# A change to a kernel

A Trainium2 kernel in raw Bass. Each change is traced through the code before it is run; then its result is given, and at the end why.

## The inputs

From the reference program:

~~~python
kernel_name = 'mk_hybrid_d1_jaxref_r8_7ec2b7'
~~~

The reference program's inputs, by name, type and shape:

~~~text
L0_attn_a_x: float32 [16, 512, 128]
L0_attn_a_W_qkv: float32 [384, 128]
L0_attn_a_b_qkv: float32 [384]
L0_attn_a_W_out: float32 [128, 128]
L0_attn_a_b_out: float32 [128]
L0_attn_a_W_gate: float32 [128, 128]
L0_attn_a_b_gate: float32 [128]
L0_attn_a_scale_gain: float32 [11, 16]
L0_attn_a_W_qscale: float32 [11, 8]
L0_attn_a_identity_bypass: float32 [16]
L0_attn_b_A: float32 [128, 128]
L0_attn_b_B: float32 [128, 128]
L0_attn_b_C: float32 [128, 128]
L0_attn_b_gamma: float32 [128]
L0_attn_b_beta: float32 [128]
L0_ffn_Wg: float32 [8, 128]
L0_ffn_W1: float32 [8, 128, 512]
L0_ffn_b1: float32 [8, 512]
L0_ffn_W2: float32 [8, 512, 128]
L0_ffn_b2: float32 [8, 128]
~~~

## The kernel

This version passes the check below. Parts that the changes do not touch are left out, as marked.

~~~python
from collections import namedtuple
from contextlib import ExitStack
import numpy as np
import concourse.bass as bass
from concourse import mybir
F32 = mybir.dt.float32
F32R = mybir.dt.float32r
I32 = mybir.dt.int32
ACT = mybir.ActivationFunctionType
ALU = mybir.AluOpType
X_AXIS = mybir.AxisListType.X
ds = bass.ds
P = 128
NB, NT, D, H, NS, NE, NH = 16, 512, 128, 16, 11, 8, 512
# ... lines 15 to 17 left out
CT = 32
CW = CT * NB
TPC = CW // P
CHUNKS = NT // CT
GROUPS = 4
GT = TILES // GROUPS
# ... lines 24 to 29 left out
HC = NH // P
RING = 6
EPS = 1e-5
D4 = [0.4829629131445341, 0.8365163037378079, 0.2241438680420134, -0.1294095225512604]
POW = [1 << m for m in range(9)]
TRI = [3 << m for m in range(8)]
PAD = 96 * NB
C_ID, C_UP, C_BLK, C_SEL = 0, 128, 256, 384
# ... lines 38 to 61 left out
class Steps:
    def __init__(self, eng, sem):
        self.eng, self.sem, self.base, self.n = eng, sem, 0, 0
    def enter(self, start, i, per):
        self.base, self.n = i * per + start, 0
    def leave(self, total):
        self.base, self.n = 0, total
    def done(self, ins):
        ins.then_inc(self.sem, 1)
        self.n += 1
    def wait(self):
        self.eng.wait_ge(self.sem, self.base + self.n)
def active(i):
    last = CT * (i + 1) - 1
    g0 = [m for m in range(8) if POW[m] <= last]
    g1 = [m for m in range(8) if TRI[m] <= last]
    return g0, g1, POW[8] <= last
# ... lines 79 to 87 stand in the diff
Slot = namedtuple("Slot", "tiles prep gather pair")
SLOTS = [
    Slot(None, 0, None, None),
    Slot(0, 1, None, None),
# ... lines 92 to 111 left out
def build(nc, a, consts, out):
    with ExitStack() as ctx:
        def sb(name, shape, dt=F32):
            return ctx.enter_context(nc.sbuf_tensor(name, shape, dt))
# ... lines 116 to 118 left out
        ys = [nc.dram_tensor(f"sorted_y{f}", (ST * P, D), F32, kind="Internal").ap() for f in range(2)]
        X = sb("X", [P, TILES * D])
        XN = sb("XN", [P, TILES * D])
        cst = sb("cst", [P, C_KEPT])
        w2 = sb("w2", [P, NE * HC * D])
        b1T = sb("b1T", [P, NE * HC])
# ... lines 125 to 129 left out
        qkvb = sb("qkvb", [P, 4])
        halfgb = sb("halfgb", [P, 1])
        brow = sb("brow", [P, 3 * D])
        zero = sb("zero", [P, 512])
# ... lines 134 to 140 stand in the diff
        nums = sb("nums", [P, 4])
        raw = sb("raw", [P, TILES * 6])
        mean = sb("mean", [P, TILES])
        rstd = sb("rstd", [P, TILES])
# ... lines 145 to 149 left out
        rstd3 = sb("rstd3", [P, TPC])
        mom = sb("mom", [P, 5 * GT])
        slot_i = sb("slot_i", [P, JOBS * GT], I32)
        te_i = sb("te_i", [1, JOBS * ST], I32)
# ... lines 154 to 161 stand in the diff
        def in_xn(n):
            at[0] += n
# ... lines 164 to 173 stand in the diff
        wload = V[:, PAD:PAD + 8 * D]
        small = V[:, PAD + 8 * D:PAD + 10 * D]
        srows = V[0:NS, PAD + 18 * D:PAD + 19 * D]
        eload = V[:, PAD + 10 * D:PAD + 18 * D]
        w8 = sb("w8", [P, TPC * H])
        w01 = [sb(f"w{g}", [P, TPC * P]) for g in range(2)]
        wt = [sb("wt0", [P, CW]), in_xn(CW), in_xn(CW)]
        af = [sb(f"af{g}", [P, CW]) for g in range(2)]
        kat = [0]
        def in_k(n):
            if kat[0] < PAD + NB * NT < kat[0] + n:
                kat[0] = PAD + NB * NT
            kat[0] += n
            end = kat[0] % (PAD + NB * NT)
            return (K if kat[0] <= PAD + NB * NT else V)[:, end - n:end]
# ... lines 189 to 191 left out
        hT = [in_k(HC * P) for _ in range(2)]
        ysb = [in_k(P) for _ in range(2)]
        lT = in_k(CW)
# ... lines 195 to 201 left out
        hid = [in_k(CW) for _ in range(2)]
        res = in_k(CW)
        xrT = in_k(CW)
        bank = [ctx.enter_context(nc.psum_tensor(f"bank{j}", [P, 512], F32)) for j in range(8)]
        names = """consts_in weights_in w2_in norm_in filled wT_psum softplus setup_done
# ... lines 207 to 214 stand in the diff
        S = {n: sem(n) for n in names}
        x_in = [sem(f"x_in{j}") for j in range(4)]
        xs_in = [sem(f"xs_in{u}") for u in range(RING)]
        w1_in = [sem(f"w1_in{u}") for u in range(RING)]
        ys_out = [sem(f"ys_out{u}") for u in range(2)]
        ident = cst[:, C_ID:C_ID + P]
        g2_first = next(i for i in range(CHUNKS) if active(i)[2])
        def sl(buf, at, width):
            return buf[:, at:at + width] if isinstance(at, int) else buf[:, ds(at, width)]
        def rows(t, at, n):
            return t[at:at + n, :] if isinstance(at, int) else t[ds(at, n), :]
        def x_dram(t, g):
            v = t.rearrange("b (g t) d -> g t b d", t=TT)
            return v[g] if isinstance(g, int) else v[ds(g, 1)].rearrange("a t b d -> (a t) b d")
        def later(i):
# ... lines 230 to 235 stand in the diff
            return (i - kind) * (products_of(kind) - 1) + (PRODUCTS_BEFORE[kind] - kind)
        def packed_experts(eng, n):
            w = ST // PACK
            return [eng.value_load(te_p[:, n * w + k:n * w + k + 1], min_val=0, max_val=NE ** PACK - 1) for k in range(w)]
        def expert(words, s):
            return (words[s // PACK] >> (3 * (s % PACK))) & (NE - 1)
        def bc_out(v):
            return v.unsqueeze(1).broadcast_to([P, TPC, D])
        block = ctx.enter_context(nc.Block())
        @block.sync
        def _(sp):
# ... lines 247 to 259 left out
            for f in range(2):
                v = xs[f].rearrange("(t p) d -> p t d", p=P)
                for t in range(0, ST, 4):
                    n = min(4, ST - t)
                    sp.dma_start(v[:, t:t + n, :],
                                 zero[:, 0:n * D].rearrange("p (t d) -> p t d", t=n)).then_inc(S["zeros_written"], 16)
            sp.wait_ge(S["resid"], CHUNKS)
# ... lines 267 to 303 left out
        def _(pool):
            step = Steps(pool, S["pool_step"])
            for k, x in enumerate((-0.5, 0.5, 1.0 / D, EPS)):
                last = nc.gpsimd.memset(nums[:, k:k + 1], x)
            step.done(last)
            step.wait()
            def moments(r, mu, rs, n):
# ... lines 311 to 319 left out
                step.wait()
                op(mu, total, phalf, ALU.mult)
                op(half, diff, phalf, ALU.mult)
                step.done(op(var, sq, inv, ALU.mult))
                step.wait()
                op(diff, half, half, ALU.mult)
                step.done(op(total, var, eps, ALU.add))
                step.wait()
                step.done(op(var, total, diff, ALU.add))
                step.wait()
                return op(rs, var, mhalf, ALU.pow)
            MOMENTS = 4
            def statistics_of(r):
                pool.wait_ge(S["stats"], (r + 1) * GC)
                ts = slice(r * GT, (r + 1) * GT)
# ... lines 335 to 340 stand in the diff
                    pool.wait_ge(S["terms_ready"], base + (j + 1))
                    if j > 1:
                        pool.wait_ge(S["terms_added"], adds + (j - 1))
                    nc.gpsimd.tensor_tensor(acc, acc if j > 1 else term[0], term[j % NTERM],
                                            ALU.add).then_inc(S["terms_added"], 1)
# ... lines 346 to 352 left out
            chunk(CHUNKS - 1, CHUNKS - 1, None)
# ... lines 354 to 404 left out
        def _(act):
            def load(dst, src):
                act.dma_start(dst, src).then_inc(S["weights_in"], 16)
# ... lines 408 to 424 left out
            step.done(nc.scalar.activation(byp[:, 1:2], byp[:, 0:1], ACT.Abs))
            step.wait()
            step.done(nc.scalar.activation(byp[:, 2:3], byp[:, 1:2], ACT.Exp, scale=-1.0))
            step.wait()
            nc.scalar.activation(byp[:, 3:4], byp[:, 2:3], ACT.Ln, bias=1.0).then_inc(S["softplus"], 1)
            act.wait_ge(S["setup_done"], 1)
            def head(n):
                act.wait_ge(S["xT_psum"], n + 1)
                nc.scalar.activation(xnT[:], bank[0][:], ACT.Copy).then_inc(S["xT_ready"], 1)
                for j, buf in ((0, K), (1, V)):
                    act.wait_ge(S["kv_psum"], n * 2 + (j + 1))
                    nc.scalar.activation(sl(buf, n * CW + PAD, CW), bank[2 + j][:], ACT.Identity,
                                         bias=qkvb[:, 1 + j:2 + j]).then_inc(S["kv_ready"], 1)
# ... lines 438 to 444 stand in the diff
                act.wait_ge(S["shifted"], n + 1)
                nc.scalar.activation(gains, gains, ACT.Exp).then_inc(S["exp"], 1)
                act.wait_ge(S["gains_ready"], n + 1)
                nc.scalar.activation(w01[0][:].rearrange("p (c m h) -> p c m h", c=TPC, h=H), by_scale[:, :, 0:8, :],
                                     ACT.Copy, scale=D4[1]).then_inc(S["scaled"], 1)
                nc.scalar.activation(w8[:].rearrange("p (c h) -> p c h", c=TPC), by_scale[:, :, 8, :],
                                     ACT.Copy, scale=D4[1]).then_inc(S["scaled"], 1)
                nc.scalar.activation(w01[1][:].rearrange("p (c m h) -> p c m h", c=TPC, h=H), by_scale[:, :, 0:8, :],
                                     ACT.Copy, scale=D4[3]).then_inc(S["scaled"], 1)
                act.wait_ge(S["rows_psum"], n + 1)
                nc.scalar.activation(wt[0][:], bank[2][:], ACT.Copy).then_inc(S["rows_ready"], 1)
# ... lines 456 to 462 stand in the diff
                nc.scalar.activation(th_new, bank[1][:], ACT.Tanh, scale=0.5, bias=halfgb[:]).then_inc(S["gate_taken"], 1)
                if nxt is not None:
                    head(nxt)
# ... lines 466 to 477 stand in the diff
                nc.scalar.activation(th, th_new, ACT.Copy).then_inc(S["gate_ready"], 1)
                if nxt is not None:
                    weights(nxt)
            head(0)
            queries(0, None)
# ... lines 483 to 487 left out
            chunk(CHUNKS - 1, CHUNKS - 1, None)
            def tokens_out(n, q):
# ... lines 490 to 492 left out
                nc.scalar.activation(xnT[:], bank[1][:], ACT.Copy).then_inc(S["f_xT"], 1)
            def logits_out(n):
                act.wait_ge(S["f_lT_psum"], (n + 1) * GC)
                act.wait_ge(S["f_lg_psum"], n)
                nc.scalar.activation(lT, bank[4][:], ACT.Copy).then_inc(S["f_lT"], 1)
            def turned(n, s):
# ... lines 499 to 502 left out
                nc.scalar.activation(xTb[u], bank[0][:, 0:P], ACT.Copy).then_inc(S["f_turned"], 1)
            def gelu(n, s, half, words):
# ... lines 505 to 509 left out
                for c in (2 * half, 2 * half + 1):
                    last = nc.scalar.activation(hT[u][:, c * P:(c + 1) * P], bank[2 + u][:, c * P:(c + 1) * P],
                                                ACT.Gelu, bias=b1T[:, ds(e * HC + c, 1)])
                if half:
                    last.then_inc(S["f_gelu"], 1)
# ... lines 515 to 518 left out
            for slot in SLOTS:
                for h in range(2):
                    c = chunk_of(slot, h)
                    for k in range(CT):
# ... lines 523 to 534 left out
                        if slot.prep is not None and h == 0:
# ... lines 536 to 539 left out
        @block.tensor
        def _(pe):
            pe.wait_ge(S["consts_in"], 32)
            pe.wait_ge(S["weights_in"], 16 * 15)
            for j in range(8):
# ... lines 545 to 553 stand in the diff
                pe.wait_ge(S["xn_ready"], n + 1)
                for c in range(TPC):
                    last = nc.tensor.transpose(bank[0][:, c * P:(c + 1) * P], xn[0][:, c * D:(c + 1) * D], ident)
                last.then_inc(S["xT_psum"], 1)
            def keys_values(n, j):
# ... lines 559 to 561 left out
                                 start=True, stop=True).then_inc(S["kv_psum"], 1)
            def queries(n):
                nc.tensor.matmul(bank[1][:], projT[:, 0:D], xnT[:], start=True, stop=True).then_inc(S["q_psum"], 1)
            def logits(n):
                pe.wait_ge(S["q_ready"], n + 1)
# ... lines 567 to 583 stand in the diff
                    cs = slice(c * D, (c + 1) * D)
                    nc.tensor.matmul(bank[0][:, cs], att[:, c * P:(c + 1) * P], outT[:], start=True, stop=False)
                    last = nc.tensor.matmul(bank[0][:, cs], ones[0:1, :], brow[0:1, 0:D], start=False, stop=True)
                last.then_inc(S["y_psum"], 1)
            sel = [cst[:, C_SEL + 32 * s:C_SEL + 32 * s + 32] for s in range(2)]
            def chunk(i, kind, nxt):
                g0, g1, g2 = active(kind)
# ... lines 591 to 610 stand in the diff
                def next_queries():
                    pe.wait_ge(S["gate_taken"], i + 1)
                    queries(nxt)
                reduce(g0, 4, () if nxt is None else (
# ... lines 615 to 634 stand in the diff
                        if nxt is not None and (g, k) == (0, 0):
# ... lines 636 to 651 stand in the diff
                    chunk(i, lo, i + 1)
            chunk(CHUNKS - 1, CHUNKS - 1, None)
            output(CHUNKS - 1)
            def columns(v, at):
                for c in range(TPC):
                    last = nc.tensor.transpose(v[:, c * P:(c + 1) * P], XN[:, at + c * D:at + (c + 1) * D], ident)
                return last
            def prep_columns(n, q):
# ... lines 660 to 662 left out
                columns(bank[1], (n % GROUPS * GC + q) * CW).then_inc(S["f_xT_psum"], 1)
# ... lines 664 to 669 left out
            def logit_rows(n):
                pe.wait_ge(S["f_lT"], n + 1)
                for c in range(TPC):
                    last = nc.tensor.transpose(bank[1][:, c * P:(c + 1) * P], lT[:, c * P:(c + 1) * P], ident)
                last.then_inc(S["f_lg_psum"], 1)
            def counts(n):
# ... lines 676 to 678 left out
                nc.tensor.matmul(bank[4][:, w:2 * w], ones[:], oh, start=True, stop=True).then_inc(S["f_counts"], 1)
            def turn(n, s):
                pe.wait_ge(xs_in[s % RING], 16 * (n * (ST // RING) + s // RING + 1))
                pe.wait_ge(S["f_turned"], n * ST + s)
                nc.tensor.transpose(bank[0][:, 0:P], xsb[s % RING], ident).then_inc(S["f_transposed"], 1)
            def hidden(n, s, half):
# ... lines 685 to 690 left out
                for c in (2 * half, 2 * half + 1):
                    last = nc.tensor.matmul(bank[2 + u][:, c * P:(c + 1) * P], w1b[s % RING][:, c * P:(c + 1) * P],
                                            xTb[u], start=True, stop=True)
                if half:
                    last.then_inc(S["f_hidden"], 1)
            def result(n, s, half, words):
# ... lines 697 to 701 left out
                for c in (2 * half, 2 * half + 1):
                    last = nc.tensor.matmul(bank[5][:, 0:D], hT[u][:, c * P:(c + 1) * P],
                                            w2[:, ds(e * (HC * D) + c * D, D)], start=(c == 0), stop=(c == HC - 1),
                                            skip_group_check=True)
                if half:
                    last.then_inc(S["f_y_psum"], 1)
# ... lines 708 to 714 left out
            def recurrence_columns(c):
# ... lines 716 to 718 left out
                columns(bank[1], c * CW).then_inc(S["r_xT_psum"], 1)
# ... lines 720 to 723 left out
            def recurrence_output(c):
                u = c % 2
                for k in range(TPC):
                    last = nc.tensor.matmul(bank[1][:, k * D:(k + 1) * D], hid[u][:, k * P:(k + 1) * P],
                                            abcT[:, 2 * D:3 * D], start=True, stop=True)
                last.then_inc(S["r_y"], 1)
            def recurrence_step(c, k):
# ... lines 731 to 733 left out
                for q in range(4):
                    last = nc.tensor.matmul(bank[6 + u][32 * q:32 * q + 32, k * NB:(k + 1) * NB],
                                            abcT[:, 32 * q:32 * q + 32], prev, start=False, stop=True,
                                            skip_group_check=True)
                last.then_inc(S["step_psum"], 1)
            pe.wait_ge(S["w2_in"], 32)
            for slot in SLOTS:
# ... lines 741 to 743 left out
                for h in range(2):
                    c = chunk_of(slot, h)
                    for k in range(CT):
# ... lines 747 to 763 left out
                        if slot.prep is not None and h == 0:
                            if k == PREP_STEPS[0] and c is not None:
                                pe.wait_ge(S["r_xT"], c + 2)
                            if k == PREP_STEPS[0] and slot.prep == JOBS - 1:
                                pe.wait_ge(S["r_stats2"], CHUNKS)
# ... lines 769 to 776 left out
                if slot.tiles is not None:
                    for half in range(2):
                        result(slot.tiles, ST - 1, half, words)
                if slot.pair == CHUNKS // 2 - 1:
                    pe.wait_ge(S["h_ready"], CHUNKS * CT + 1)
                    recurrence_output(CHUNKS - 1)
        @block.vector
        def _(dve):
            V_ = nc.vector
            step = Steps(dve, S["dve_step"])
            V_.memset(zero[:], 0.0)
            V_.memset(ones[:], 1.0).then_inc(S["filled"], 1)
            V_.memset(K[:, 0:PAD], 0.0)
            V_.memset(V[:, 0:PAD], 0.0)
            step.done(V_.memset(wgT[:], 0.0))
# ... lines 792 to 799 stand in the diff
            step.done(V_.scalar_tensor_tensor(out=byp[:, 4:5], in0=byp[:, 0:1], scalar=0.0, in1=byp[:, 3:4],
                                              op0=ALU.max, op1=ALU.add))
            step.wait()
            step.done(V_.tensor_scalar(byp[:, 5:6], byp[:, 4:5], D4[0], None, ALU.add))
            step.wait()
            V_.tensor_scalar(blkw[:], cst[:, C_BLK:C_BLK + P], byp[:, 5:6], None, ALU.mult)
            dve.wait_ge(S["wT_psum"], 1)
            V_.tensor_copy(projT[:], bank[0][:])
            V_.tensor_tensor(mqs[:].rearrange("p (h s) -> p h s", h=H),
                             cst[:, C_HM:C_HM + H].unsqueeze(2).broadcast_to([P, H, NS]),
                             bank[2][:, 64:64 + NS].unsqueeze(1).broadcast_to([P, H, NS]), ALU.mult)
            V_.tensor_scalar(outT[:], bank[1][:, 0:D], 0.5, None, ALU.mult)
# ... lines 812 to 819 stand in the diff
                    last = V_.bn_stats(raw_of(c), src(c))
                last.then_inc(ready, 1)
            def stats(r):
                for n in range(r * GC, (r + 1) * GC):
                    dve.wait_ge(x_in[n % 4], 16 * TPC * (n // 4 + 1))
                    statistics(lambda c: X[:, n * CW + c * D:n * CW + (c + 1) * D],
                               lambda c: raw[:, 6 * (n * TPC + c):6 * (n * TPC + c + 1)], S["stats"])
            def normalise(n):
                if later(n):
                    dve.wait_ge(S["xT_psum"], n)
                for c in range(TPC):
                    last = V_.tensor_scalar(xn[0][:, c * D:(c + 1) * D], sl(X, n * CW + c * D, D),
                                            sl(mean, n * TPC + c, 1), sl(rstd, n * TPC + c, 1), ALU.subtract, ALU.mult)
# ... lines 833 to 850 stand in the diff
                step.done(V_.tensor_reduce(gsum, g3, X_AXIS, ALU.add))
                step.wait()
                step.done(V_.reciprocal(gmax, gsum))
                step.wait()
                V_.tensor_tensor(g3, g3, gmax.unsqueeze(2).broadcast_to([P, TPC * H, NS]),
                                 ALU.mult).then_inc(S["gains_ready"], 1)
            def shift_weights(n):
                by_scale = gains.rearrange("p (c h s) -> p c s h", c=TPC, h=H)
                wv = w01[0][:].rearrange("p (c m h) -> p c m h", c=TPC, h=H)
                dve.wait_ge(S["scaled"], n * 3 + 3)
                for c in range(TPC):
                    V_.scalar_tensor_tensor(out=wv[:, c, 1:8, :], in0=by_scale[:, c, 0:7, :], scalar=D4[2],
                                            in1=wv[:, c, 1:8, :], op0=ALU.mult, op1=ALU.add)
                w8v = w8[:].rearrange("p (c h) -> p c h", c=TPC)
                V_.scalar_tensor_tensor(out=w8v, in0=by_scale[:, :, 7, :], scalar=D4[2], in1=w8v,
                                        op0=ALU.mult, op1=ALU.add).then_inc(S["weights_ready"], 1)
            def gate(n, adds):
                dve.wait_ge(S["gate_ready"], n + 1)
                dve.wait_ge(S["terms_added"], adds)
                V_.scalar_tensor_tensor(out=att, in0=th, scalar=1.0, in1=acc, op0=ALU.add,
                                        op1=ALU.mult).then_inc(S["gated"], 1)
# ... lines 872 to 884 stand in the diff
                    elif later(i):
                        dve.wait_ge(S["products_used"], base)
                    V_.tensor_tensor(prod[j % NPROD], qT, sl(K, i * CW + (PAD - NB * shifts[j]), CW),
                                     ALU.mult).then_inc(S["products_ready"], 1)
                def pack(g, bk, used, h=P):
# ... lines 890 to 898 stand in the diff
                        dve.wait_ge(S["products_used"], base + 1)
                    else:
                        dve.wait_ge(S["spread_ready"], adds + j)
                    if j >= NTERM:
                        dve.wait_ge(S["terms_added"], adds + max(1, j - NTERM))
                    elif later(i):
                        dve.wait_ge(S["terms_added"], adds)
                    V_.tensor_tensor(term[j % NTERM], bank[6 + j % 2][:], sl(V, i * CW + (PAD - NB * shifts[j]), CW),
                                     ALU.mult).then_inc(S["terms_ready"], 1)
                dve.wait_ge(S["q_ready"], i + 1)
                dve.wait_ge(S["kv_ready"], i * 2 + 2)
                if nxt is not None:
# ... lines 911 to 926 stand in the diff
                make_term(0)
# ... lines 928 to 935 stand in the diff
                        residual(i - 1)
                    if nxt is not None:
                        if j == 3:
                            shift_logits(nxt)
                        if j == 6:
                            softmax(nxt)
                        if j == 8:
                            shift_weights(nxt)
# ... lines 944 to 963 left out
            dve.wait_ge(S["resid"], CHUNKS)
            def normalised(chunk, t, mu, rs, ready):
                for c in range(TPC):
                    at = chunk * CW + c * D
                    last = V_.tensor_scalar(XN[:, at:at + D], X[:, at:at + D], mu[:, t + c:t + c + 1],
                                            rs[:, t + c:t + c + 1], ALU.subtract, ALU.mult)
                last.then_inc(ready, 1)
# ... lines 971 to 980 left out
            def choose(n):
# ... lines 982 to 988 left out
                step.wait()
                step.done(V_.tensor_tensor(v3(tmp), v3(lg), m64.unsqueeze(2).broadcast_to(full), ALU.is_equal))
                step.wait()
                step.done(V_.tensor_tensor(v3(tmp), v3(tmp), rev, ALU.mult))
                step.wait()
                step.done(V_.tensor_reduce(m64, v3(tmp), X_AXIS, ALU.max))
                step.wait()
                V_.tensor_tensor(v3(oh), v3(tmp), m64.unsqueeze(2).broadcast_to(full), ALU.is_equal).then_inc(
                    S["f_onehot"], 1)
            def assign(n):
# ... lines 999 to 1002 left out
                for e in range(NE):
                    last = V_.tensor_tensor_scan(inc3[:, e, :], ones[:, 0:GT], tot[:, :, e], 0.0, ALU.mult, ALU.add)
                step.done(last)
                step.wait()
# ... lines 1007 to 1009 left out
                step.wait()
                step.done(V_.tensor_reduce(ntl, tmp3, X_AXIS, ALU.add))
                step.wait()
                step.done(V_.tensor_tensor_scan(ctl, ones[:, 0:NE], ntl, 0.0, ALU.mult, ALU.add))
                step.wait()
                step.done(V_.tensor_tensor(bas, ctl, ntl, ALU.subtract))
                step.done(V_.tensor_tensor(v3(tmp), incl.rearrange("p (e g) -> p g e", e=NE), tot, ALU.subtract))
                step.wait()
                step.done(V_.tensor_tensor(v3(tmp), v3(tmp), below, ALU.add))
                step.wait()
                step.done(V_.scalar_tensor_tensor(out=v3(tmp), in0=bas.unsqueeze(1).broadcast_to(full), scalar=float(P),
                                                  in1=v3(tmp), op0=ALU.mult, op1=ALU.add))
                step.wait()
                step.done(V_.tensor_tensor(tmp, tmp, oh, ALU.mult))
                step.wait()
                step.done(V_.tensor_reduce(slotf, v3(tmp), X_AXIS, ALU.add))
                step.wait()
# ... lines 1027 to 1030 left out
                step.wait()
                step.done(V_.tensor_reduce(tef[0:1, :], t3v, X_AXIS, ALU.add))
                step.wait()
                V_.tensor_copy(te_i[:, n * ST:(n + 1) * ST], tef[0:1, :])
                step.done(V_.tensor_tensor(t3[0:1, 0:ST], tef[0:1, :], cst[0:1, C_PW:C_PW + ST], ALU.mult))
                step.wait()
                step.done(V_.tensor_reduce(tef[0:1, 0:ST // PACK], t3[0:1, 0:ST].rearrange("p (w k) -> p w k", k=PACK),
                                           X_AXIS, ALU.add))
                step.wait()
                V_.tensor_copy(te_p[:, n * (ST // PACK):(n + 1) * (ST // PACK)], tef[0:1, 0:ST // PACK]).then_inc(
                    S["f_slots_ready"], 1)
            def result(n, s, words):
# ... lines 1043 to 1047 left out
                V_.tensor_tensor(ysb[u], bank[5][:, 0:D], b2bc[:, ds(e * D, D)],
                                 ALU.add).then_inc(S["f_y_ready"], 1)
            def add_results(n):
                dve.wait_ge(S["f_gathered"], 16 * GT * (n + 1))
                at, w = n % GROUPS * GT * D, GT * D
                V_.tensor_tensor(X[:, at:at + w], X[:, at:at + w], XN[:, at:at + w], ALU.add).then_inc(S["f_added"], 1)
# ... lines 1054 to 1065 left out
            def out_stats(c):
# ... lines 1067 to 1071 left out
                step.wait()
                statistics(lambda k: res[:, k * D:(k + 1) * D], lambda k: raw2[:, 6 * k:6 * k + 6], S["r_stats2"])
            def out_residual(c):
                dve.wait_ge(S["r_rstd2"], c + 1)
                for k in range(TPC):
                    last = V_.tensor_scalar(res[:, k * D:(k + 1) * D], res[:, k * D:(k + 1) * D],
                                            mean2[:, k:k + 1], rstd2[:, k:k + 1], ALU.subtract, ALU.mult)
                step.done(last)
                step.wait()
                r3 = res.rearrange("p (c d) -> p c d", d=D)
                step.done(V_.tensor_tensor(r3, r3, bc_out(brow[:, D:2 * D]), ALU.mult))
                step.wait()
                step.done(V_.tensor_tensor(r3, r3, bc_out(brow[:, 2 * D:3 * D]), ALU.add))
                step.wait()
                at = c * CW
                V_.tensor_tensor(X[:, at:at + CW], X[:, at:at + CW], res, ALU.add).then_inc(S["r_out"], 1)
            dve.wait_ge(S["w2_in"], 32)
            V_.memset(hid[1][:, CW - NB:CW], 0.0).then_inc(S["h_ready"], 1)
            for slot in SLOTS:
# ... lines 1091 to 1095 left out
                for h in range(2):
# ... lines 1097 to 1112 left out
                    if slot.prep == JOBS - 1 and h == 0:
                        out_stats(CHUNKS - 1)
                        out_residual(CHUNKS - 1)
                        dve.wait_ge(S["r_out"], CHUNKS)
# ... lines 1117 to 1163 left out
~~~

## The check

Each version is built for the chip and then run in the instruction-level simulator with its race detector on. The run must end, and the outputs must be finite and agree with the reference within bounds. A version can fail by a data race, a semaphore race, a deadlock, NaN or inf, wrong values, a read of memory that it has not written, or a refusal by the build. The simulator fills memory that was never written with NaN and refuses most reads of bytes that still belong to an earlier tile.

## Change 1, to the kernel above

~~~diff
--- before.py
+++ after.py
@@ -79,9 +79,12 @@
 def products_of(i):
     g0, g1, g2 = active(i)
     return 1 + len(g0) + len(g1) + int(g2)
+def pool_products(i):
+    return min(4, len(active(i)[1]) - 1) + int(active(i)[2])
 RANGES = [(1, 2), (2, 3), (3, 4), (4, 6), (6, 8), (8, 12), (12, CHUNKS - 1)]
 for _lo, _hi in RANGES:
     assert all(active(x) == active(_lo) for x in range(_lo, _hi))
+POOL_BEFORE = [sum(pool_products(x) for x in range(i)) for i in range(CHUNKS + 1)]
 PRODUCTS_BEFORE = [sum(products_of(x) for x in range(i)) for i in range(CHUNKS + 1)]
 def chunk_of(slot, h):
     return None if slot.pair is None else 2 * slot.pair + h
@@ -134,7 +137,6 @@
         ones = sb("ones", [P, P])
         mqs = sb("mqs", [P, H * NS])
         prow = sb("prow", [1, H * NS])
-        prior = sb("prior", [P, H * NS])
         byp = sb("byp", [P, 6])
         blkw = sb("blkw", [P, P])
         esel = sb("esel", [P, 8 * P], F32R)
@@ -154,8 +156,8 @@
         te_p = sb("te_p", [1, JOBS * ST // PACK], I32)
         xn = [sb("xn0", [P, CW])]
         xnT = sb("xnT", [P, CW])
-        ah = [sb(f"ah{g}", [P, CW], F32R) for g in range(3)]
-        al = [sb(f"al{g}", [P, CW], F32R) for g in range(3)]
+        ah = [sb(f"ah{g}", [P, CW], F32R) for g in range(2)]
+        al = [sb(f"al{g}", [P, CW], F32R) for g in range(2)]
         K = sb("K", [P, PAD + NB * NT])
         V = sb("V", [P, PAD + NB * NT])
         at = [0]
@@ -164,10 +166,11 @@
             assert at[0] <= TILES * D
             return XN[:, at[0] - n:at[0]]
         qT, th, acc, att = in_xn(CW), in_xn(CW), in_xn(CW), in_xn(CW)
-        NPROD = NTERM = 8
-        spare = [w2[:, j * CW:(j + 1) * CW] for j in range(NPROD)]
-        prod = [in_xn(CW) for _ in range(NPROD // 2)] + spare[0:NPROD // 2]
-        term = [in_xn(CW) for _ in range(NTERM // 2)] + spare[NPROD // 2:]
+        NPROD, NTERM = 5, 6
+        spare = [w2[:, j * CW:(j + 1) * CW] for j in range(8)]
+        prod = [in_xn(CW) for _ in range(NPROD)]
+        term = [in_xn(CW) for _ in range(2)] + spare[0:4]
+        pool_prod = spare[4:8] + [in_xn(CW)]
         th_new = b2bc[:, 0:CW]
         gains = in_xn(TPC * H * NS)
         gmax, gsum = in_xn(TPC * H), in_xn(TPC * H)
@@ -207,8 +210,8 @@
             zeros_written dve_step act_step pool_step
             stats rstd xn_ready xT_psum xT_ready kv_psum kv_ready q_psum q_ready gate_psum gate_taken gate_ready
             logits shifted exp gains_ready scaled weights_ready rows_psum rows_ready
-            products_ready products_used a0_ready a1_ready a2_ready a0_high a1_high a2_high
-            a0_low a1_low a2_low spread_ready terms_ready terms_added gated y_psum resid
+            products_ready pool_products products_used a0_ready a1_ready a2_ready a0_high a1_high
+            a0_low a1_low spread_ready terms_ready terms_added gated y_psum resid
             r_stats r_rstd r_xn r_xT_psum r_xT r_xb step_psum h_ready r_y r_stats2 r_rstd2 r_out
             f_stats f_rstd f_xn f_xT_psum f_xT f_lT_psum f_lT f_lg_psum f_lg f_onehot f_counts f_slots_ready f_scattered
             f_transposed f_turned f_hidden f_gelu f_y_psum f_y_ready f_gathered f_added out_stored""".split()
@@ -230,6 +233,15 @@
             return not isinstance(i, int) or i > 0
         def before(i, kind):
             return PRODUCTS_BEFORE[i] if isinstance(i, int) else (i - kind) * products_of(kind) + PRODUCTS_BEFORE[kind]
+        def pool_before(i, kind):
+            return POOL_BEFORE[i] if isinstance(i, int) else (i - kind) * pool_products(kind) + POOL_BEFORE[kind]
+        def vector_before(i, kind):
+            if isinstance(i, int):
+                return PRODUCTS_BEFORE[i] - POOL_BEFORE[i]
+            return (i - kind) * (products_of(kind) - pool_products(kind)) + (PRODUCTS_BEFORE[kind] - POOL_BEFORE[kind])
+        def shifts_of(kind):
+            g0, g1, g2 = active(kind)
+            return [0] + [POW[m] for m in g0] + [TRI[m] for m in g1] + ([POW[8]] if g2 else [])
         def spread_before(i, kind):
             if isinstance(i, int):
                 return PRODUCTS_BEFORE[i] - i
@@ -335,6 +347,14 @@
                 moments(raw[:, r * GT * 6:(r + 1) * GT * 6], mean[:, ts], rstd[:, ts], GT).then_inc(S["rstd"], 1)
             def chunk(i, kind, nxt):
                 n, base, adds = products_of(kind), before(i, kind), spread_before(i, kind)
+                pool.wait_ge(S["q_ready"], i + 1)
+                pool.wait_ge(S["kv_ready"], i * 2 + 2)
+                if later(i):
+                    pool.wait_ge(S["products_used"], base)
+                for j in range(pool_products(kind)):
+                    shift = shifts_of(kind)[n - pool_products(kind) + j]
+                    nc.gpsimd.tensor_tensor(pool_prod[j], qT, sl(K, i * CW + (PAD - NB * shift), CW),
+                                            ALU.mult).then_inc(S["pool_products"], 1)
                 if later(i):
                     pool.wait_ge(S["gated"], i)
                 for j in range(1, n):
@@ -438,7 +458,8 @@
             def queries(n, products):
                 act.wait_ge(S["q_psum"], n + 1)
                 if products is not None:
-                    act.wait_ge(S["products_ready"], products)
+                    act.wait_ge(S["products_ready"], products[0])
+                    act.wait_ge(S["pool_products"], products[1])
                 nc.scalar.activation(qT, bank[1][:], ACT.Identity, bias=qkvb[:, 0:1]).then_inc(S["q_ready"], 1)
             by_scale = gains.rearrange("p (c h s) -> p c s h", c=TPC, h=H)
             def weights(n):
@@ -456,7 +477,8 @@
                 nc.scalar.activation(wt[1], bank[3][:], ACT.Copy).then_inc(S["rows_ready"], 1)
                 nc.scalar.activation(wt[2][0:H, :], bank[0][0:H, :], ACT.Copy).then_inc(S["rows_ready"], 1)
             def chunk(i, kind, nxt):
-                n, base = products_of(kind), before(i, kind)
+                own = pool_products(kind)
+                made = (vector_before(i, kind) + (products_of(kind) - own), pool_before(i, kind) + own)
                 act.wait_ge(S["gate_psum"], i + 1)
                 if later(i):
                     act.wait_ge(S["gate_ready"], i)
@@ -466,12 +488,9 @@
                 act.wait_ge(S["a0_ready"], i + 1)
                 nc.scalar.activation(ah[0][:], af[0][:], ACT.Copy).then_inc(S["a0_high"], 1)
                 if nxt is not None:
-                    queries(nxt, base + n)
+                    queries(nxt, made)
                 act.wait_ge(S["a1_ready"], i + 1)
                 nc.scalar.activation(ah[1][:], af[1][:], ACT.Copy).then_inc(S["a1_high"], 1)
-                if kind >= g2_first:
-                    act.wait_ge(S["a2_ready"], i + (1 - g2_first))
-                    nc.scalar.activation(ah[2][0:H, :], af[0][0:H, :], ACT.Copy).then_inc(S["a2_high"], 1)
                 if later(i):
                     act.wait_ge(S["gated"], i)
                 act.wait_ge(S["gate_taken"], i + 1)
@@ -545,9 +564,8 @@
                 nc.tensor.transpose(bank[j // 4][:, (j % 4) * P:(j % 4 + 1) * P], wload[:, j * D:(j + 1) * D], ident)
             nc.tensor.transpose(bank[2][:, 0:NE], small[0:NE, 0:D], ident[0:NE, 0:NE])
             nc.tensor.transpose(bank[2][:, 32:64], small[0:32, P:2 * P], ident[0:32, 0:32])
-            nc.tensor.transpose(bank[2][:, 64:64 + NS], srows, ident[0:NS, 0:NS])
+            nc.tensor.transpose(bank[2][:, 64:64 + NS], srows, ident[0:NS, 0:NS]).then_inc(S["wT_psum"], 1)
             pe.wait_ge(S["filled"], 1)
-            nc.tensor.matmul(bank[3][:, 0:H * NS], ones[0:1, :], prow[:], start=True, stop=True).then_inc(S["wT_psum"], 1)
             pe.wait_ge(S["setup_done"], 1)
             pe.wait_ge(S["norm_in"], 16 * 3)
             def tokens(n):
@@ -567,17 +585,19 @@
                 pe.wait_ge(S["kv_ready"], n * 2 + 2)
                 w = H * NS
                 for c in range(TPC):
-                    last = nc.tensor.matmul(bank[2 + c // 2][:, (c % 2) * w:(c % 2 + 1) * w], qT[:, c * P:(c + 1) * P],
-                                            mqs[:], start=True, stop=True)
+                    dst = bank[2 + c // 2][:, (c % 2) * w:(c % 2 + 1) * w]
+                    nc.tensor.matmul(dst, qT[:, c * P:(c + 1) * P], mqs[:], start=True, stop=False)
+                    last = nc.tensor.matmul(dst, ones[0:1, :], prow[:], start=False, stop=True)
                 last.then_inc(S["logits"], 1)
-            def weight_rows(n):
+            def weight_rows(n, first, end):
                 pe.wait_ge(S["weights_ready"], n + 1)
-                for c in range(TPC):
+                for c in range(first, end):
                     cs = slice(c * P, (c + 1) * P)
                     nc.tensor.transpose(bank[2][:, cs], w01[0][:, cs], ident)
                     nc.tensor.transpose(bank[3][:, cs], w01[1][:, cs], ident)
                     last = nc.tensor.transpose(bank[0][0:H, cs], w8[:, c * H:(c + 1) * H], ident)
-                last.then_inc(S["rows_psum"], 1)
+                if end == TPC:
+                    last.then_inc(S["rows_psum"], 1)
             def output(n):
                 pe.wait_ge(S["gated"], n + 1)
                 for c in range(TPC):
@@ -591,20 +611,27 @@
                 base = before(i, kind)
                 if later(i):
                     pe.wait_ge(S["terms_ready"], base)
-                pe.wait_ge(S["products_ready"], base + 1)
+                pe.wait_ge(S["products_ready"], vector_before(i, kind) + 1)
                 nc.tensor.matmul(bank[6][:], blkw[:], prod[0], start=True, stop=True).then_inc(S["products_used"], 1)
                 pe.wait_ge(S["rows_ready"], i * 3 + 3)
                 nc.tensor.matmul(bank[1][:], projT[:, 3 * D:4 * D], xnT[:], start=True, stop=True).then_inc(S["gate_psum"], 1)
                 count = [0]
+                mine = products_of(kind) - pool_products(kind)
+                def next_product():
+                    count[0] += 1
+                    j = count[0]
+                    if j < mine:
+                        pe.wait_ge(S["products_ready"], vector_before(i, kind) + (j + 1))
+                        return prod[j % NPROD]
+                    pe.wait_ge(S["pool_products"], pool_before(i, kind) + (j - mine + 1))
+                    return pool_prod[j - mine]
                 def reduce(ms, bk, between=()):
                     for q in range(4):
                         if 2 * q not in ms:
                             nc.tensor.matmul(bank[bk][32 * q:32 * q + 32, :], sel[0], zero[:], start=True, stop=True)
                     for m in ms:
                         q, s = divmod(m, 2)
-                        count[0] += 1
-                        pe.wait_ge(S["products_ready"], base + (count[0] + 1))
-                        nc.tensor.matmul(bank[bk][32 * q:32 * q + 32, :], sel[s], prod[count[0] % NPROD], start=(s == 0),
+                        nc.tensor.matmul(bank[bk][32 * q:32 * q + 32, :], sel[s], next_product(), start=(s == 0),
                                          stop=(s == 1 or m + 1 not in ms)).then_inc(S["products_used"], 1)
                         if m < len(between):
                             between[m]()
@@ -615,20 +642,24 @@
                     lambda: None, lambda: tokens(nxt), lambda: None, lambda: keys_values(nxt, 0)))
                 reduce(g1, 5, () if nxt is None else (lambda: keys_values(nxt, 1), lambda: None, next_queries))
                 if g2:
-                    count[0] += 1
-                    pe.wait_ge(S["products_ready"], base + (count[0] + 1))
+                    product = next_product()
                     pe.wait_ge(S["a0_ready"], i + 1)
-                    nc.tensor.matmul(bank[4][0:32, :], sel[0], prod[count[0] % NPROD], start=True,
+                    nc.tensor.matmul(bank[4][0:32, :], sel[0], product, start=True,
                                      stop=True).then_inc(S["products_used"], 1)
                 j = 0
                 for g, ms in enumerate((g0, g1, [0] if g2 else [])):
-                    if ms:
-                        pe.wait_ge(S[f"a{g}_low"], i + 1 if g < 2 else i + (1 - g2_first))
+                    if ms and g < 2:
+                        pe.wait_ge(S[f"a{g}_low"], i + 1)
                     for k, m in enumerate(ms):
                         j += 1
                         if j >= 2:
                             pe.wait_ge(S["terms_ready"], base + (j - 1))
                         lhs = esel[:, m * P:(m + 1) * P]
+                        if g == 2:
+                            pe.wait_ge(S["a2_ready"], i + (1 - g2_first))
+                            nc.tensor.matmul(bank[6 + j % 2][:], lhs[0:H, :].bitcast(F32), af[0][0:H, :], start=True,
+                                             stop=True).then_inc(S["spread_ready"], 1)
+                            continue
                         nc.tensor.matmul(bank[6 + j % 2][:], lhs, ah[g][:], start=True, stop=False)
                         nc.tensor.matmul(bank[6 + j % 2][:], lhs, al[g][:], start=False, stop=True).then_inc(
                             S["spread_ready"], 1)
@@ -636,16 +667,16 @@
                             logits(nxt)
                         if later(i) and (g, k) == (0, 2):
                             output(i - 1)
-                        if nxt is not None and (g, k) == (1, 2):
-                            if later(i):
+                        if nxt is not None and j >= 9 and j - 9 < TPC:
+                            if later(i) and j == 9:
                                 pe.wait_ge(S["resid"], i)
-                            weight_rows(nxt)
+                            weight_rows(nxt, j - 9, TPC if j == products_of(kind) - 1 else j - 8)
             tokens(0)
             keys_values(0, 0)
             keys_values(0, 1)
             queries(0)
             logits(0)
-            weight_rows(0)
+            weight_rows(0, 0, TPC)
             chunk(0, 0, 1)
             for lo, hi in RANGES:
                 with pe.Fori(lo, hi) as i:
@@ -792,8 +823,6 @@
             dve.wait_ge(S["consts_in"], 32)
             V_.tensor_copy(esel[:], eload)
             dve.wait_ge(S["filled"], 1)
-            for t in (ah[2], al[2]):
-                V_.tensor_copy(t[:], zero[:])
             dve.wait_ge(S["weights_in"], 16 * 15)
             V_.tensor_scalar(halfgb[:], qkvb[:, 3:4], 0.5, None, ALU.mult)
             dve.wait_ge(S["softplus"], 1)
@@ -812,8 +841,7 @@
             V_.tensor_copy(abcT[:], bank[1][:, D:4 * D])
             step.wait()
             V_.tensor_copy(wgT[:, 0:NE], bank[2][:, 0:NE])
-            V_.tensor_copy(b1T[:], bank[2][:, 32:64])
-            V_.tensor_copy(prior[:], bank[3][:, 0:H * NS]).then_inc(S["setup_done"], 1)
+            V_.tensor_copy(b1T[:], bank[2][:, 32:64]).then_inc(S["setup_done"], 1)
             dve.wait_ge(S["setup_done"], 1)
             def statistics(src, raw_of, ready):
                 for c in range(TPC):
@@ -833,18 +861,17 @@
                 last.then_inc(S["xn_ready"], 1)
             def shift_logits(n):
                 dve.wait_ge(S["logits"], n + 1)
-                w = H * NS
-                g3 = gains.rearrange("p (ch s) -> p ch s", s=NS)
+                w, hs = 2 * H * NS, 2 * H
+                lv = [bank[2 + k][:, 0:w].rearrange("p (ch s) -> p ch s", s=NS) for k in range(2)]
                 for k in range(2):
-                    last = V_.tensor_tensor(gains[:, k * 2 * w:(k + 1) * 2 * w].rearrange("p (c w) -> p c w", c=2),
-                                            bank[2 + k][:, 0:2 * w].rearrange("p (c w) -> p c w", c=2),
-                                            prior[:].unsqueeze(1).broadcast_to([P, 2, w]), ALU.add)
+                    last = V_.tensor_reduce(gmax[:, k * hs:(k + 1) * hs], lv[k], X_AXIS, ALU.max)
                 step.done(last)
                 step.wait()
-                step.done(V_.tensor_reduce(gmax, g3, X_AXIS, ALU.max))
-                step.wait()
-                V_.tensor_tensor(g3, g3, gmax.unsqueeze(2).broadcast_to([P, TPC * H, NS]),
-                                 ALU.subtract).then_inc(S["shifted"], 1)
+                for k in range(2):
+                    last = V_.tensor_tensor(gains[:, k * w:(k + 1) * w].rearrange("p (ch s) -> p ch s", s=NS), lv[k],
+                                            gmax[:, k * hs:(k + 1) * hs].unsqueeze(2).broadcast_to([P, hs, NS]),
+                                            ALU.subtract)
+                last.then_inc(S["shifted"], 1)
             def softmax(n):
                 g3 = gains.rearrange("p (ch s) -> p ch s", s=NS)
                 dve.wait_ge(S["exp"], n + 1)
@@ -872,13 +899,12 @@
             def residual(n):
                 dve.wait_ge(S["y_psum"], n + 1)
                 V_.tensor_tensor(sl(X, n * CW, CW), sl(X, n * CW, CW), bank[0][:], ALU.add).then_inc(S["resid"], 1)
-            STEPS = 4
+            STEPS = 3
             def chunk(i, kind, nxt):
                 g0, g1, g2 = active(kind)
                 n, base = products_of(kind), before(i, kind)
                 adds = spread_before(i, kind)
-                shifts = [0] + [POW[m] for m in g0] + [TRI[m] for m in g1] + ([POW[8]] if g2 else [])
-                assert len(shifts) == n
+                shifts, mine = shifts_of(kind), n - pool_products(kind)
                 def product(j):
                     if j >= NPROD:
                         dve.wait_ge(S["products_used"], base + (j - NPROD + 1))
@@ -890,9 +916,9 @@
                     dve.wait_ge(S["products_used"], used)
                     V_.tensor_tensor(af[g % 2][0:h, :], bank[bk][0:h, :], wt[g][0:h, :], ALU.mult).then_inc(
                         S[f"a{g}_ready"], 1)
-                def low(g, h=P):
-                    dve.wait_ge(S[f"a{g}_high"], i + 1 if g < 2 else i + (1 - g2_first))
-                    V_.tensor_tensor(al[g][0:h, :], af[g % 2][0:h, :], ah[g][0:h, :].bitcast(F32),
+                def low(g):
+                    dve.wait_ge(S[f"a{g}_high"], i + 1)
+                    V_.tensor_tensor(al[g][:], af[g][:], ah[g][:].bitcast(F32),
                                      ALU.subtract).then_inc(S[f"a{g}_low"], 1)
                 def make_term(j):
                     if j == 0:
@@ -911,16 +937,14 @@
                     normalise(nxt)
                 for j in range(0, 5):
                     product(j)
-                split = 1 + len(g0) + 3
+                split = min(1 + len(g0) + 3, mine)
                 for j in range(5, split):
                     product(j)
                 dve.wait_ge(S["rows_ready"], i * 3 + 3)
                 pack(0, 4, base + (1 + len(g0)))
-                for j in range(split, 1 + len(g0) + len(g1)):
+                for j in range(split, mine):
                     product(j)
                 low(0)
-                if g2:
-                    product(n - 1)
                 pack(1, 5, base + (1 + len(g0) + len(g1)))
                 if later(i):
                     gate(i - 1, adds)
@@ -928,8 +952,6 @@
                 if g2:
                     pack(2, 4, base + n, H)
                 low(1)
-                if g2:
-                    low(2, H)
                 for j in range(1, n):
                     make_term(j)
                     if later(i) and j == 5:
~~~

### Trace

1. Hunks in order.
 - `pool_products`, `POOL_BEFORE`: counts of products moved to GpSimd.
 - `prior` removed; `ah`, `al` cut from three buffers to two.
 - `NPROD, NTERM = 5, 6`, with a new `pool_prod` of five buffers.
 - Semaphores: `pool_products` added; `a2_high`, `a2_low` removed.
 - Helpers `pool_before`, `vector_before`, `shifts_of`.
 - The GpSimd chunk makes products; ScalarE's `queries` waits on two counters; ScalarE's `ah[2]` copy is removed.
 - Setup matmul into bank 3 removed; `logits` adds `prow` by matmul; `weight_rows` is split.
 - TensorE picks products by `next_product`; the g2 spread reads `af[0]` directly in fp32.
 - VectorE: zeroing of `ah[2]`/`al[2]` removed, `setup_done` moved, `shift_logits` reads PSUM, `STEPS = 3`, products stop at `mine`, `low(2)` removed.

2. Sizes. XN has 64*128 = 8192 columns. Taken: four of 512 (2048), five `prod` (4608), two `term` (5632), one `pool_prod` (6144), gains 704 (6848), gmax and gsum 128 (6976), two `wt` (8000). That fits `assert at[0] <= TILES * D`. `spare` is 8*512 = 4096 = NE*HC*D columns of `w2`: [0:4] for term, [4:8] for pool, disjoint. SBUF use falls.

3. Counts (n, pool, mine). i=0: g0 5, g1 4, so 10, 3, 7. i=1: 12, 4, 8. i=2: 13, 4, 9. i=3: 14, 4, 10. i=4: 15, 4, 11. i=6: 16, 4, 12. i=8: 17, 5, 12. i=12 and i=15: 18, 5, 13. At most five pool products, matching five buffers. TensorE uses index j from `prod[j % NPROD]` for j < mine, else `pool_prod[j - mine]`; GpSimd computes `shifts_of(kind)[n - pool_products(kind) + j]`. For i=8, pool j=0 is shift index 12, and TensorE's j=12 reads `pool_prod[0]`. They agree.

4. Is a product buffer overwritten early? `product(j)` for j >= 5 waits `products_used` base+j-4, which is the use of j-5. `products_used` still counts all n per chunk, in TensorE order, so `base` is right. GpSimd waits `products_used` base before its first write of a later chunk. For Fori trips, `vector_before` and `pool_before` are linear in i within a range of equal `active`; at i=9, kind 8 each adds 12 and 5. Closed.

5. Is `qT` overwritten under GpSimd's reads? `queries(nxt, made)` waits `products_ready` for all vector products and `pool_products` for all pool ones, each incremented on completion. TensorE's `logits` read precedes the next `q_psum` increment, and matmuls complete in program order. Closed.

6. GpSimd's K reads. It waits `kv_ready` i*2+2, so all chunks up to i are written. Offsets: i=8 shift 256 gives 4096+1536-4096 = 1536; i=12 shift 384 gives 1536; i=1 shift 48 gives 1280, in the pad. The pad comes from VectorE's `V_.memset(K[:, 0:PAD], 0.0)`, ahead of `step.done` and the wait before `setup_done`; ScalarE waits `setup_done` before producing `q_ready`. VectorE is strict FIFO by the Trainium skill's PSUM page, so the later increment covers the memset. Chunk i+1 of K lies past GpSimd's reads. Operands are SBUF only, as GpSimd requires.

7. Can GpSimd stall the ring? In chunk i it makes products before `pool.wait_ge(S["gated"], i)`. VectorE's `gate(i - 1, ...)` stands after `pack(1...)`, which needs those pool products; they are already made by then. They need `q_ready` i+1 from chunk i-1 and the adds of chunk i-1, whose terms VectorE has finished. No cycle.

8. VectorE against TensorE. `split` is 7 for i=0, 8 for i=1, 12 for i=6 and up; i=12 makes product 12 after `pack(0)`. Product 11 needs base+7 uses. TensorE's early hooks need `xn_ready`, from `normalise(nxt)` before the products, and `xT_ready`, from ScalarE's `head`. `head` then needs `keys_values(nxt, 1)` at g1's m=0, index 1+len(g0): 6 at i=0 (mine 7), 8 at i=2 (mine 9), 9 at i=12 (mine 13), always a vector product already made before `pack(0)`. TensorE's `rows_ready` belongs to the previous chunk. No cycle.

9. Terms. Term j reuses slot j-6 and waits `adds + max(1, j - NTERM)`: j=6 needs add 1, which reads terms 0 and 1; j=7 also needs add 1; j=8 needs add 2. Correct.

10. `weight_rows`. i=0: last j is 9, columns 0..4 at once. i=1: (0,1), (1,2), then j=11 gives (2,4). i=2 and later: four single columns at j=9..12. `rows_psum` rises exactly once per chunk. `weights_ready` comes from VectorE after term 8, whose spread is already issued, and spread 9 stands before the wait. Banks 2 and 3 were last read by `shift_logits`, earlier on VectorE; bank 0 is guarded by `resid` at j=9.

11. `logits`: each group is `start=True` then `start=False` on the same columns, finished before the next group in that bank clears the bits. The accumulation holds. `prow` was read by the old setup matmul behind the same `weights_in` wait; `ones` is behind `filled`. Its loading DMA is left out.

12. `shift_logits`: bank 2+k gives 32 groups of 11, `gmax` halves of 32, `gains` halves of 352, matching c,h,s order. One PSUM input per instruction. Steps: 1 here plus 2 in `softmax` equals `STEPS = 3`. A `step.wait()` separates the maximum from its read.

13. The g2 path. `pack(2, 4, base + n, H)` writes `af[0][0:H]` and raises `a2_ready`; at i=8 the target is 1. Removed waits: `low(2)` had kept ScalarE's read of `af[0]` ahead of later writes, and that read is gone. Does the next `pack(0)` overwrite `af[0]` under TensorE? It waits `products_used` of chunk i+1, incremented by TensorE after the spread. Bank 4's next writes follow TensorE's `a2_ready` wait. Both operands are F32 over 16 partitions, esel block 0; the rows zeroed before are not read now. The skipped code after `continue` concerns j <= 12, while g2 is j=16 or 17.

14. Setup: `wT_psum` now sits on the last transpose, completing after the others; VectorE reads banks 0 to 2 and then raises `setup_done` on the `b1T` copy, which TensorE awaits. `prior` has no remaining reader in view. `ah[2]` neither; the left-out lines are not judged.

15. No fault was found. The riskiest new access is GpSimd's read of `qT` beside ScalarE's overwrite, closed by `act.wait_ge(S["pool_products"], products[1])`; next is TensorE's direct `af[0]` read, closed by the `a2_ready` wait and by `products_used` ahead of the next `pack(0)`. The forecast is that this version passes.

Verdict before the run: it passes the check (chance of passing: 88 in 100).

### Result

The version failed with a data race.

~~~text
RaceCondition: Single-core race (core 0)
WRITE(af0) without proper synchronization with prior op READ(af0) which is DVE instruction #479, but this WRITE is only synchronized with DVE instructions through #478.
Prior Instruction I-29827 : DVE TensorTensor wait:S[a0_high]>=R[DVE_tmp_29630] out=[dt.float32r@al0_set:[[512, 128], [1, 512]]] in=[dt.float32@af0_set:[[512, 128], [1, 512]], dt.float32@ah0_set:[[512, 128], [1, 512]]] op=AluOpType.subtract  update:S[a0_low]++1
Current Instruction I-29847 : DVE TensorTensor wait:S[products_used]>=R[DVE_tmp_29844] out=[dt.float32@af0_set:[[512, 16], [1, 512]]] in=[dt.float32@bank4_set:[[512, 16], [1, 512]], dt.float32@XN_set+7488:[[8192, 16], [1, 512]]] op=AluOpType.mult  update:S[a2_ready]++1
~~~

## Trying a fix

The current instruction #I-29847, waiting `products_used`, is `pack(2, 4, base + n, H)`, overwriting 16 rows of `af[0]`. The prior I-29827, DVE instruction #479, is `low(0)`, reading `af[0]`; the write is ordered only through #478. Before, `product(n - 1)` stood after `low(0)` on VectorE: TensorE waited for its `products_ready`, then raised `products_used` to `base + n`, so that wait also covered `low(0)`. The change deleted this `product(n - 1)`; GpSimd makes the last five products, needing nothing from `low(0)`. The repair must wait for completion of `low(0)`, whose own count is `a0_low`, `i + 1`. Waiting just before `pack(2)` keeps the moved products. Next-chunk `pack(0)` and `pack(1)` still follow VectorE products issued after the earlier reads, so they need nothing.

~~~diff
--- before.py
+++ after.py
@@ -951,4 +951,5 @@
                 make_term(0)
                 if g2:
+                    dve.wait_ge(S["a0_low"], i + 1)
                     pack(2, 4, base + n, H)
                 low(1)
~~~

`low(0)` raises `a0_low` once per chunk, so `i + 1` counts exactly this chunk's read, and `pack(2)` then starts after it. `low(0)` precedes the wait on VectorE and depends only on `a0_high`, so no cycle arises. Later increments come from the same engine, after the wait. No space is added. The remaining risk is a second fault in the g2 chunks, which start at chunk 8, such as the direct `af[0]` matmul or left-out lines. Chance of passing: 88 in 100.

The patched version passed the check.

The run confirms that the `a0_low` wait orders `low(0)` before `pack(2, ...)` and that no second fault shows in the later g2 chunks; the patched version was not run on a chip. The patch cures the fault. It gives up only a possible overlap of these two instructions, which the version before the change did not have either, and keeps all products moved to GpSimd.

## Why change 1 failed

The rule comes from the message: VectorE program order alone does not count; a later write needs a wait or an explicit drain that covers completion of the earlier read.

On a chip the harm is unclear: the Trainium skill calls the VectorE queue strict FIFO with a pipeline flush after each op, and says that this does not make a read-after-write safe, a hazard that one intervening VectorE op removed in its measurements. The pair here is a write after a read, with `pack(1, ...)` issued between the two. Not run on a chip.

The trace in hindsight. Step 13 went wrong. It took up the removed waits with "`low(2)` had kept ScalarE's read of `af[0]` ahead of later writes, and that read is gone", then tested only the next chunk's `pack(0)` against TensorE. VectorE's own earlier read, `low(0)`, was never set against `pack(2)` in the same chunk. Its account of what was removed also left out `product(n - 1)`, deleted directly after `low(0)`; listing what that product's completion had implied would have exposed the loss. The removed ScalarE copy had waited `a2_ready`, after `pack(2)`, so it never guarded this pair.

Step 6 stands: it lets a later VectorE completion that is waited for cover an earlier memset; the pair in step 13 had no such completion behind its wait. In step 15 the two closures hold, but the forecast of a pass was wrong, and the pair at fault is not among the accesses that it ranks as riskiest.

To carry over. When a product or other instruction is moved off an engine, check which earlier accesses on that engine its completion count had been covering, and test every later write to a reused buffer such as `af[g % 2]` against reads by the same engine too.
